# A change to a kernel

A Trainium2 kernel in raw Bass. Each change is traced through the code before it is run; then its result is given, and at the end why.

## The inputs

The reference program's inputs, by name, type and shape:

~~~text
L0_attn_x: float32 [1, 1024, 256]
L0_attn_Wq: float32 [256, 256]
L0_attn_bq: float32 [256]
L0_attn_Wk: float32 [256, 256]
L0_attn_bk: float32 [256]
L0_attn_Wv: float32 [256, 256]
L0_attn_bv: float32 [256]
L0_attn_Wo: float32 [256, 256]
L0_attn_bo: float32 [256]
L0_ffn_gate_w: float32 [16, 256]
L0_ffn_gate_b: float32 [16]
L0_ffn_w1: float32 [16, 176, 256]
L0_ffn_b1: float32 [16, 176]
L0_ffn_w2: float32 [16, 256, 176]
L0_ffn_b2: float32 [16, 256]
L0_ffn_w3: float32 [16, 176, 256]
L0_ffn_b3: float32 [16, 176]
L0_ffn_ws1: float32 [352, 256]
L0_ffn_bs1: float32 [352]
L0_ffn_ws2: float32 [256, 352]
L0_ffn_bs2: float32 [256]
L0_ffn_ws3: float32 [352, 256]
L0_ffn_bs3: float32 [352]
L1_attn_W_qkv: float32 [256, 3072]
L1_attn_W_out: float32 [2048, 256]
L1_attn_s: float32 [1, 8, 4]
L1_ffn_ln1_w: float32 [256]
L1_ffn_ln2_w: float32 [256]
L1_ffn_Wq: float32 [256, 256]
L1_ffn_Wk: float32 [256, 256]
L1_ffn_Wv: float32 [256, 256]
L1_ffn_Wo: float32 [256, 256]
L1_ffn_A: float32 [256, 16]
L1_ffn_B: float32 [16, 1024]
L1_ffn_W_in_base: float32 [1024, 256]
L1_ffn_W_up_base: float32 [1024, 256]
L1_ffn_W_down: float32 [256, 1024]
L2_attn_Wq: float32 [2048, 256]
L2_attn_Wk: float32 [2048, 256]
L2_attn_Wv: float32 [2048, 256]
L2_attn_Wg: float32 [2048, 256]
L2_attn_Wo: float32 [256, 2048]
L2_attn_Ws1: float32 [16, 256]
L2_attn_Ws2: float32 [1024, 16]
L2_attn_bs2: float32 [1024]
L2_attn_g_norm_weight: float32 [128]
L2_ffn_gate: float32 [256, 32]
L2_ffn_gate_up_proj: float32 [32, 256, 192]
L2_ffn_down_proj: float32 [32, 96, 256]
L3_attn_Wq: float32 [256, 256]
L3_attn_Wv: float32 [256, 256]
L3_attn_Wg: float32 [256, 256]
L3_attn_Wo: float32 [256, 256]
L3_attn_beta: float32 [16]
L3_attn_ln_g: float32 [256]
L3_attn_ln_b: float32 [256]
L3_ffn_gate_weight: float32 [16, 256]
L3_ffn_expert_bias: float32 [16]
L3_ffn_gate_proj: float32 [16, 128, 256]
L3_ffn_up_proj: float32 [16, 128, 256]
L3_ffn_down_proj: float32 [16, 256, 128]
L3_ffn_shared_gate: float32 [128, 256]
L3_ffn_shared_up: float32 [128, 256]
L3_ffn_shared_down: float32 [256, 128]
~~~

## The kernel

This version passes the check below. Parts that the changes do not touch are left out, as marked.

~~~python
import numpy as np
import concourse.bass as bass
from concourse import mybir
from contextlib import ExitStack
F32 = mybir.dt.float32
F32R = mybir.dt.float32r
BF16 = mybir.dt.bfloat16
ALU = mybir.AluOpType
ACT = mybir.ActivationFunctionType
AX = mybir.AxisListType
P = 128
T = 1024
D = 256
DC = D // P
HALF = 512
NH = T // HALF
TB = T // P
# ... lines 18 to 21 left out
def half(h):
    return slice(h * HALF, (h + 1) * HALF)
class Core:
    def __init__(self, nc, ctx):
        self.nc = nc
        self.pair = [ctx.enter_context(nc.psum_tensor(f"bank{i}", [P, 2, HALF], F32)) for i in range(4)]
        self.bank = [self.pair[i // 2][:, i % 2, :] for i in range(8)]
        sb = lambda name, shape, dt=F32: ctx.enter_context(nc.sbuf_tensor(name, shape, dt))
# ... lines 30 to 45 left out
def load_inputs(nc, core, x_in, consts):
    x_loaded, c_loaded, made = map(nc.alloc_semaphore, ("x_loaded", "c_loaded", "c_made"))
    with nc.Block() as block:
# ... lines 49 to 58 left out
        def _(pool):
            pool.memset(core.eps5[:, :], 1e-5).then_inc(made, 1)
            pool.memset(core.eps6[:, :], 1e-6).then_inc(made, 1)
            pool.wait_ge(c_loaded, 32)
            pool.tensor_scalar(core.zero_r[:, :], core.ident[:, :], 0.0, None, ALU.mult).then_inc(made, 1)
            pool.tensor_scalar(core.ones_r[:, :], core.ident[:, :], 0.0, 1.0, ALU.mult, ALU.add).then_inc(made, 1)
            pool.tensor_copy(core.ident_b[:, :], core.ident[:, :]).then_inc(made, 1)
            pool.wait_ge(made, 5)
# ... lines 67 to 73 left out
def norm(nc, core, name, src, center, eps, dst=None, gain=None, split=True, shift=None, sync=None, gpsimd=None,
         tensor=None, room=None):
    dst = core.xn if dst is None else dst
    with ExitStack() as ctx:
        sem = lambda n: nc.alloc_semaphore(f"{name}_{n}")
        sb = lambda n, shape, dt=F32: ctx.enter_context(nc.sbuf_tensor(f"{name}_{n}", shape, dt))
# ... lines 80 to 222 left out
def top_mask(dve, link, mask, work, top, n, k):
# ... lines 224 to 227 left out
    link(dve.tensor_scalar(mask, work[:, :, 0:n], 2.9e38, None, ALU.is_ge))
def moe(nc, core, name, w_dram, n_chunks, n_ahead, kind=None, E=16, top_k=0, gate_w=None, bias_row=None, sel_w=None,
# ... lines 230 to 232 left out
    G, U, DN, B, WCOLS = ffn_cols(kc)
    first = shared if routed else n_chunks
    with ExitStack() as ctx:
        sem = lambda n: nc.alloc_semaphore(f"{name}_{n}")
        sb = lambda n, shape, dt=F32: ctx.enter_context(nc.sbuf_tensor(f"{name}_{n}", shape, dt))
# ... lines 238 to 245 left out
        sg = sb("sg", [P, 2, HALF])
        tf = sb("tf", [P, 2, HALF])
        hf = sb("hf", [P, 2, HALF])
        hh = sb("hhi", [P, 2, HALF], F32R)
        hl = sb("hlo", [P, 2, HALF], F32R)
# ... lines 251 to 254 left out
        if routed:
            gate_in, bias_in, sel_in, b2_in = map(sem, ("gate_in", "bias_in", "sel_in", "b2_in"))
            logits_ready, shifted, exp_ready, cw_ready, chain, made, sel_ready = map(
                sem, ("lg", "sh", "ex", "cw", "chain", "made", "sel_ready"))
# ... lines 259 to 265 left out
            mask = sb("mask", [P, TB, E])
# ... lines 267 to 307 left out
        def first_split(pool):
            if routed:
                pool.memset(parts[:, :, :], 0.0).then_inc(made, 1)
                pool.wait_ge(made, 1)
                pool.memset(parts[:, :, 96:97], 1.0).then_inc(made, 1)
# ... lines 313 to 361 left out
        def _(pe):
            def gemm(out, cols, n_k, slot, h):
                n = 0
                for k in range(n_k):
                    c0 = cols + k * P
                    xh = core.xh[:, k, half(h)] if k < DC else z_h[:, half(h)]
                    xl = core.xl[:, k, half(h)] if k < DC else z_l[:, half(h)]
                    for w, x in ((wh, xh), (wl, xh), (wh, xl)):
                        mm = pe.matmul(out[:, :], w[:, slot, c0:c0 + P], x, start=n == 0, stop=n == 3 * n_k - 1)
                        n += 1
                return mm
            def down(k, slot, h):
                pe.wait_ge(hl_ready, k + 1)
                begin = isinstance(k, int) and k < 2
                for m in range(DC):
                    c0 = DN + m * P
                    for n, (w, x) in enumerate(((wh, hh), (wl, hh), (wh, hl))):
                        mm = pe.matmul(acc[m][h][:, :], w[:, slot, c0:c0 + P], x[:, h, :], start=begin and n == 0,
# ... lines 380 to 428 left out
        def _(act):
# ... lines 430 to 460 left out
            def rows(c, i, slot):
# ... lines 462 to 472 left out
            chunks(act, rows)
        @block.vector
        def _(dve):
            n = [0]
            def link(*steps):
                for ins in steps:
                    ins.then_inc(chain, 1)
                n[0] += len(steps)
# ... lines 481 to 500 left out
            def choose_groups():
# ... lines 502 to 514 left out
                m4 = mask[:, :, :].rearrange("p t (g j) -> p t g j", j=E // N_G)
                link(dve.tensor_scalar(gmask[:, :, :], gmask[:, :, :], -1.0, 1.0e30, ALU.add, ALU.mult))
                link(dve.tensor_copy(m4, gm))
                link(dve.tensor_tensor(work[:, :, 0:E], work[:, :, 0:E], mask[:, :, :], ALU.add))
            def choose():
                if kind == "groups":
                    choose_groups()
                top_mask(dve, link, mask[:, :, :], work, top, E, top_k)
            def weigh():
                link(dve.tensor_tensor(pr[:, :, :], pr[:, :, :], mask[:, :, :], ALU.mult))
# ... lines 525 to 532 left out
                dve.wait_ge(made, 2)
                for j in range(3):
                    part = parts[:, :, 32 * j:32 * j + E]
                    link(dve.tensor_copy(part_b[:, :, :], pr[:, :, :]))
                    ins = dve.tensor_copy(part, part_b[:, :, :])
                    if j < 2:
                        link(ins)
                        link(dve.tensor_tensor(pr[:, :, :], pr[:, :, :], part, ALU.subtract))
# ... lines 541 to 562 left out
            def rows(c, i, slot):
# ... lines 564 to 591 left out
            chunks(dve, rows)
# ... lines 593 to 604 left out
def decay_attention(nc, core, w_dram, cols_dram, before):
    with ExitStack() as outer:
# ... lines 607 to 613 left out
        V, Q, G, O = (j * D for j in range(4))
        with ExitStack() as ctx:
            sem = lambda n: nc.alloc_semaphore(f"l3a_{n}")
# ... lines 617 to 624 left out
            def first_loads(sp):
                for j, (part, dram) in enumerate(srcs):
                    sp.dma_start(raw[:, :, part], dram).then_inc(w_in[j], 16)
                    if j == 1:
                        sp.dma_start(cols[:, :, :], cols_dram).then_inc(cols_in, 16)
            def low(pool, j):
                part = srcs[j][0]
                pool.wait_ge(hi, j + 1)
                pool.tensor_tensor(wl[:, :, part], raw[:, :, part], wh[:, :, part].bitcast(F32),
                                   ALU.subtract).then_inc(lo, 1)
            def first_splits(pool):
                for j in range(AHEAD):
                    part = srcs[j][0]
                    pool.wait_ge(w_in[j], 16)
                    core.pool_copy(pool, wh[:, :, part], raw[:, :, part]).then_inc(hi, 1)
# ... lines 640 to 643 left out
            def _(act):
                for j in range(AHEAD, 4):
                    part = srcs[j][0]
                    act.wait_ge(w_in[j], 16)
                    act.activation(wh[:, :, part], raw[:, :, part], ACT.Copy).then_inc(hi, 1)
# ... lines 649 to 659 left out
            def _(pe):
                def project(part, banks, ready):
                    for n in range(DC * NH):
                        m, h = n // NH, n % NH
                        w = slice(part + m * P, part + (m + 1) * P)
# ... lines 665 to 670 left out
                project(Q, lambda n: 4 + n, q_ready)
# ... lines 672 to 675 left out
            def _(dve):
                dve.wait_ge(lam_ready, 1)
                for n in range(DC * NH):
# ... lines 679 to 682 left out
                    dve.tensor_tensor_scan(states[:, m, half(h)], lam[:, m:m + 1].to_broadcast([P, HALF]),
                                           core.bank[n][:, :],
                                           states[:, m, HALF - 1:HALF] if h else 0.0,
# ... lines 686 to 693 left out
        with ExitStack() as ctx:
            sem = lambda n: nc.alloc_semaphore(f"l3o_{n}")
# ... lines 696 to 729 left out
def project(nc, core, name, n_chunks, w_dram, tables, out, biases, v_w, v_bias, v_out, v_heads, v_dim,
# ... lines 731 to 734 left out
    with ExitStack() as ctx:
        sem = lambda n: nc.alloc_semaphore(f"{name}_{n}")
        sb = lambda n, shape, dt=F32: ctx.enter_context(nc.sbuf_tensor(f"{name}_{n}", shape, dt))
        SLOTS = 4
# ... lines 739 to 750 left out
        if rope:
            tab = sb("tab", [P, 2, T])
            swap = sb("swap", [P, 2, HALF])
            t2 = sb("t2", [P, 2, HALF])
# ... lines 755 to 782 left out
        before(sync=first_loads, gpsimd=first_splits)
# ... lines 784 to 925 left out
                        dve.wait_ge(sin_done, k + 3)
                        dve.tensor_tensor(out[:, c, half(h)], core.bank[2 * slot + h][:, :], t2[:, h, :],
                                          ALU.add).then_inc(out_done, 1)
                chunks(dve, turn)
            if vector is not None:
                vector(dve, written)
            if v_bias is not None:
                dve.wait_ge(vb_in, 16)
            for t in range(TB):
                dve.wait_ge(v_ready, t + 1)
                ps = core.bank[t % 4][:, 0:NV].rearrange("p (h d) -> p h d", d=v_dim)
                if v_bias is None:
                    dve.tensor_copy(v_out[:, t, :, 0:v_dim], ps).then_inc(v_read, 1)
                else:
                    dve.tensor_tensor(v_out[:, t, :, 0:v_dim], ps, vb[:, :].rearrange("p (h d) -> p h d", d=v_dim),
                                      ALU.add).then_inc(v_read, 1)
def attend_causal(nc, core, name, qk, v, scale, masks_dram, before, sync, gpsimd):
    QUADS = 4
    UNITS = [(2 * g + b, h) for g in range(2) for h in range(NH) for b in range(2)]
    KEYS_OF = (4, 8)
    K = 64
    NP = 12
    SLOTS = 3
    PLACES = ((0, 2), (1,), (0, 1), (2,))
    steps = [(w, kb) for w, (Q, h) in enumerate(UNITS) for kb in range(KEYS_OF[h])]
    visits = [(w, qb, s) for w, (Q, h) in enumerate(UNITS) for qb in range(4 * h, 4 * h + 4) for s in range(h + 1)]
    LAST_VISIT = [max(x for x, vi in enumerate(visits) if vi[0] == w) for w in range(len(UNITS))]
    LAST_STEP = [max(x for x, st in enumerate(steps) if st[0] == w) for w in range(len(UNITS))]
    def visits_by(g):
        return min(len(visits), (6, 7, 8, 10, 12, 14, 16)[g] if g < 7 else g + 10)
    after = [[] for _ in range(len(steps) + 6)]
    for g in range(len(steps)):
        for x in range(visits_by(g - 1) if g else 4, visits_by(g)):
            after[g].append(("A", x))
            for w in range(1, len(UNITS)):
                if LAST_VISIT[w] == x:
                    after[g + 1].insert(0, ("M", w))
    for w in range(len(UNITS)):
        after[LAST_STEP[w] + 3].append(("D", w))
        after[LAST_STEP[w] + 5].append(("R", w))
    head = [("P", i, c) for i in range(2) for c in range(2)]
    for x in range(4):
        head += [("A", x), ("P", 2 + x // 2, x % 2)]
    head.append(("M", 0))
    FIRST = [e for e in head if e[0] == "P"]
    for Q in range(2, QUADS):
        x = min(x for x, vi in enumerate(visits) if UNITS[vi[0]][0] == Q)
        first = min(g for g in range(len(steps)) if ("A", x) in after[g])
        for i in range(4):
            after[first - 3 + min(i, 2)].append(("P", 2 * Q + i // 2, i % 2))
    placed = [e for e in head if e[0] == "P"] + [e for es in after for e in es if e[0] == "P"]
    after = [[e for k in ("A", "MP", "DR") for e in es if e[0] in k] for es in after]
    order = head + [e for es in after for e in es]
    uses = []
    for e in order:
        if e not in FIRST:
            uses += [("A", e[1], 0), ("A", e[1], 1)] if e[0] == "A" else [e]
    use = {e: u for u, e in enumerate(uses)}
    def width(g):
        w, kb = steps[g]
        h = UNITS[w][1]
        c0 = max(0, (kb - 4 * h) * P)
        return c0, HALF - c0, kb >= 4 * h
    with ExitStack() as ctx:
        sem = lambda n: nc.alloc_semaphore(f"{name}_{n}")
        sb = lambda n, shape, dt=F32: ctx.enter_context(nc.sbuf_tensor(f"{name}_{n}", shape, dt))
        c_in, made, hi, lo = sem("c_in"), sem("made"), sem("hi"), (sem("lo0"), sem("lo1"))
        lo_again, rounded = sem("lo_again"), sem("rounded")
        first_placed = sem("first_placed")
        a_ready, a_read, m_steps, m_added = sem("a_ready"), sem("a_read"), sem("m_steps"), sem("m_added")
        s_ready, p_ready, av_done = sem("s_ready"), sem("p_ready"), sem("av_done")
        ou_done, r_steps, rx_done, on_done = sem("ou"), sem("r_steps"), sem("rx"), sem("on")
        h2 = sb("h2", [P, 2, T], F32R)
        l2 = sb("l2", [P, 2, T], F32R)
        HI = (h2, core.xh)
        LO = (l2, core.xl)
        mk_raw = sb("mk_raw", [P, 2, 2 * P + 64])
        mk = sb("mk", [P, 2, 2 * P + 64], BF16)
        nident = sb("nident", [P, P], F32R)
        put = sb("put", [P, 4, 4, P], F32R)
        one_row = sb("one_row", [P, 1])
        mpos = sb("mpos", [P, 2, 8, P], F32R)
        def masks_in(sp, written):
            sp.dma_start(mk_raw[:, :, :], masks_dram[:, :, 0:2 * P + 64]).then_inc(c_in, 16)
        def high(act, c):
            act.activation(HI[c // 2][:, c % 2, :], qk[:, c, :], ACT.Copy).then_inc(hi, 1)
        def low(eng, c, done):
            eng.wait_ge(hi, c + 1)
            eng.tensor_tensor(LO[c // 2][:, c % 2, :], qk[:, c, :], HI[c // 2][:, c % 2, :].bitcast(F32),
                              ALU.subtract).then_inc(done, 1)
        def first_high(act, written):
            for c in range(2):
                written(act, c)
                high(act, c)
        def first_low(dve, written):
            low(dve, 0, lo[0])
        def constants(pool):
            pool.memset(put[:, :, :, :].bitcast(F32), 0.0).then_inc(made, 1)
            pool.wait_ge(made, 1)
            columns = core.ident[:, :].rearrange("p (n v u) -> p v u n", v=4, u=2)
            for kind, places in enumerate(PLACES):
                rows = put[:, kind, :, :].rearrange("p v (u n) -> p v u n", u=2)
                for s in places:
                    pool.tensor_scalar(rows[:, :, :, 16 * s:16 * s + 16], columns, 1.0, None,
                                       ALU.mult).then_inc(made, 1)
            pool.tensor_tensor(one_row[:, :], core.ident[:, 48:49], core.ident[:, 112:113], ALU.add).then_inc(made, 1)
        def masks(pool, written):
            low(pool, 1, lo_again)
            pool.memset(mpos[:, :, :, :].bitcast(F32), 0.0).then_inc(made, 1)
            pool.wait_ge(c_in, 16)
            pool.tensor_copy(mk[:, :, :], mk_raw[:, :, :]).then_inc(made, 1)
            pool.tensor_scalar(nident[:, :], core.ident[:, :], -1.0, None, ALU.mult).then_inc(made, 1)
        before(constants, sync=masks_in, gpsimd=masks, scalar=first_high, vector=first_low)
        qt = sb("qt", [P, 2 * SLOTS, T], F32R)
        kt = sb("kt", [P, 2 * SLOTS, T], F32R)
        mseg = sb("mseg", [P, 2, 4, 4, 2])
        prob = sb("prob", [P, NP, HALF])
        ou = sb("ou", [P, 2, HALF])
        den = sb("den", [P, 4, 4])
        rx = sb("rx", [P, 4, 4, 32])
        ring = (core.pair[0], core.pair[3])
        block = ctx.enter_context(nc.Block())
        def spare(key):
            if key in FIRST:
                return core.pair[1 + FIRST.index(key) % 2]
            return ring[use[key] % 2]
        def wait_spare(pe, key):
            if key in FIRST:
                if FIRST.index(key) >= 2:
                    pe.wait_ge(rounded, FIRST.index(key) - 1)
                return
            u = use[key] - 2
            if u < 0:
                return
            was = uses[u]
            if was[0] == "A":
                pe.wait_ge(a_read, 2 * was[1] + was[2] + 1)
            elif was[0] == "M":
                pe.wait_ge(m_added, was[1] + 1)
            elif was[0] == "P":
                pe.wait_ge(rounded, placed.index(was) + 1)
            elif was[0] == "D":
                pe.wait_ge(r_steps, 2 * was[1] + 1)
            else:
                pe.wait_ge(on_done, was[1] + 1)
        def seg(x):
            w, qb, s = visits[x]
            diag = s == UNITS[w][1]
            return qb, s, ((qb + 1) * P - s * HALF if diag else HALF), diag
        @block.sync
        def _(sp):
            sync(sp)
        @block.gpsimd
        def _(pool):
            for c in range(2, 4):
                low(pool, c, lo[1])
            gpsimd(pool)
        @block.tensor
        def _(pe):
            def mask(pe, out, kind, c, u):
                rows = slice(64 * u, 64 * u + 64)
                return pe.matmul(out, mk[rows, kind, c * P:(c + 1) * P], mk[rows, kind, 2 * P:2 * P + 64], start=False,
                                 stop=c == 1, tile_position=(64 * u, 0))
            def place(i, c):
                g = i // 4
                wait_spare(pe, ("P", i, c))
                ps = spare(("P", i, c))
                if g:
                    pe.wait_ge(lo[1], c + 1)
                for t in range(NH):
                    pe.matmul(ps[:, t, :], put[:, 2 * c, i % 4, :], HI[g][:, c, half(t)], start=True, stop=False)
                    mm = pe.matmul(ps[:, t, :], put[:, 2 * c + 1, i % 4, :], LO[g][:, c, half(t)], start=False,
                                   stop=True)
                mm.then_inc(first_placed if ("P", i, c) in FIRST else a_ready, 1)
            def maxima(x):
                w = visits[x][0]
                Q, h = UNITS[w]
                qb, s, n, diag = seg(x)
                if h == 0 and qb == 0:
                    pe.wait_ge(rounded, 4 * (Q + 1))
                for p in range(2):
                    wait_spare(pe, ("A", x, p))
                    ps = spare(("A", x, p))
                    for u in range(2):
                        rows = slice(64 * u, 64 * u + K)
                        mm = pe.matmul(ps[:, u, 0:n], qt[rows, 2 * (Q % SLOTS) + p, qb * P:(qb + 1) * P],
                                       kt[rows, 2 * (Q % SLOTS) + p, s * HALF:s * HALF + n], start=True, stop=not diag,
                                       tile_position=(64 * u, 0))
                    if not diag:
                        mm.then_inc(a_ready, 1)
                    elif x < 4:
                        mask_pair(x, p, n)
                if diag and x >= 4:
                    for p in range(2):
                        mask_pair(x, p, n)
            def mask_pair(x, p, n):
                ps = spare(("A", x, p))
                for c in range(2):
                    for u in range(2):
                        mm = mask(pe, ps[:, u, n - P + 64 * c:n - P + 64 * c + 64], 0, c, u)
                mm.then_inc(a_ready, 1)
            def max_rows(w):
                wait_spare(pe, ("M", w))
                pe.wait_ge(m_steps, w + 1)
                ps = spare(("M", w))
                for i in range(8):
                    mm = pe.matmul(ps[:, i // 4, (i % 4) * P:(i % 4 + 1) * P], mpos[:, w % 2, i, :], nident[:, :],
                                   start=True, stop=True)
                mm.then_inc(a_ready, 1)
            def scores(g, p):
                w, kb = steps[g]
                Q, h = UNITS[w]
                c0, n, diag = width(g)
                if kb == 0 and p == 0:
                    pe.wait_ge(m_added, w + 1)
                    pe.wait_ge(rounded, len(FIRST))
                if 4 * g + 2 * p >= 2:
                    pe.wait_ge(p_ready, 4 * g + 2 * p - 1)
                for u in range(2):
                    t = 4 * g + 2 * p + u
                    rows = slice(64 * u, 64 * u + K)
                    mm = pe.matmul(core.bank[2 + t % 3][:, 0:n], kt[rows, 2 * (Q % SLOTS) + p, kb * P:(kb + 1) * P],
                                   qt[rows, 2 * (Q % SLOTS) + p, h * HALF + c0:(h + 1) * HALF], start=True,
                                   stop=not diag, tile_position=(64 * u, 0))
                    if not diag:
                        mm.then_inc(s_ready, 1)
                if diag:
                    for c in range(2):
                        for u in range(2):
                            t = 4 * g + 2 * p + u
                            mm = mask(pe, core.bank[2 + t % 3][:, 64 * c:64 * c + 64], 1, c, u)
                            if c == 1:
                                mm.then_inc(s_ready, 1)
            def values(g):
                w, kb = steps[g]
                Q, h = UNITS[w]
                c0, n, diag = width(g)
                if kb == 0 and w:
                    pe.wait_ge(ou_done, w)
                pe.wait_ge(p_ready, 4 * g + 4)
                for b in range(4):
                    mm = pe.matmul(core.bank[5][32 * b:32 * b + 32, c0:HALF], v[:, kb, 4 * Q + b, :],
                                   prob[:, (4 * g + b) % NP, 0:n], start=kb == 0, stop=kb == KEYS_OF[h] - 1,
                                   skip_group_check=True, tile_position=(0, 32 * b))
                mm.then_inc(av_done, 1)
            def sums(w):
                wait_spare(pe, ("D", w))
                pe.wait_ge(ou_done, w + 1)
                ps = spare(("D", w))
                for b in range(4):
                    mm = pe.transpose(ps[:, 0, b * P:(b + 1) * P], ou[:, w % 2, b * P:(b + 1) * P], core.ident[:, :])
                mm.then_inc(a_ready, 1)
            def inverse(w):
                wait_spare(pe, ("R", w))
                pe.wait_ge(rx_done, w + 1)
                ps = spare(("R", w))
                for b in range(4):
                    mm = pe.transpose(ps[:, 0, b * P:(b + 1) * P], rx[:, b, :, :].rearrange("p a d -> p (a d)"),
                                      core.ident[:, :])
                mm.then_inc(a_ready, 1)
            def others(events):
                for kind, x, *c in events:
                    if kind == "A":
                        maxima(x)
                    elif kind == "M":
                        max_rows(x)
                    elif kind == "D":
                        sums(x)
                    elif kind == "P":
                        place(x, c[0])
                    else:
                        inverse(x)
            others(head)
            for g in range(len(steps) + 6):
                events = [e for e in after[g] if e[0] in "APM"]
                if g < len(steps):
                    scores(g, 0)
                    others(events[:1])
                    scores(g, 1)
                    events = events[1:]
                others(events)
                if 0 < g <= len(steps):
                    values(g - 1)
                others([e for e in after[g] if e[0] in "DR"])
        @block.scalar
        def _(act):
            def rounding(i, c):
                Q = i // 2
                if Q >= SLOTS and i % 2 == 0:
                    act.wait_ge(s_ready, 4 * (LAST_STEP[UNITS.index((Q - SLOTS, 1))] + 1))
                if ("P", i, c) in FIRST:
                    act.wait_ge(first_placed, FIRST.index(("P", i, c)) + 1)
                else:
                    act.wait_ge(a_ready, use["P", i, c] + 1)
                dst = (qt, kt)[c][:, 2 * (Q % SLOTS) + i % 2, :]
                src = spare(("P", i, c)).rearrange("p h q -> p (h q)")
                if c == 0:
                    act.activation(dst, src, ACT.Copy).then_inc(rounded, 1)
                else:
                    act.activation(dst, src, ACT.Identity, bias=one_row[:, :]).then_inc(rounded, 1)
            for kind, i, *c in head:
                if kind == "P":
                    rounding(i, c[0])
            for g in range(len(steps) + 6):
                if g < len(steps):
                    c0, n, diag = width(g)
                    for b in range(4):
                        t = 4 * g + b
                        if t >= NP:
                            act.wait_ge(av_done, (t - NP) // 4 + 1)
                        act.wait_ge(s_ready, t + 1)
                        act.activation(prob[:, t % NP, 0:n], core.bank[2 + t % 3][:, 0:n], ACT.Exp,
                                       scale=scale).then_inc(p_ready, 1)
                if 8 <= g < 10:
                    high(act, g - 6)
                for e in after[g]:
                    if e[0] == "P":
                        rounding(e[1], e[2])
                for w in range(len(UNITS)):
                    if LAST_STEP[w] + 1 == g:
                        act.wait_ge(av_done, g)
                        if w >= 2:
                            act.wait_ge(on_done, w - 1)
                        act.activation(ou[:, w % 2, :], core.bank[5][:, :], ACT.Copy).then_inc(ou_done, 1)
                    if LAST_STEP[w] + 4 == g:
                        act.wait_ge(r_steps, 2 * w + 2)
                        act.activation(rx[:, :, :, :], den[:, :, :].unsqueeze(3).to_broadcast([P, 4, 4, 32]),
                                       ACT.Copy).then_inc(rx_done, 1)
        @block.vector
        def _(dve):
            def maxima(x):
                w = visits[x][0]
                h = UNITS[w][1]
                qb, s, n, diag = seg(x)
                for p in range(2):
                    dve.wait_ge(a_ready, use["A", x, p] + 1)
                    dve.tensor_reduce(mseg[:, w % 2, 2 * p:2 * p + 2, qb % 4, s], spare(("A", x, p))[:, :, 0:n], AX.X,
                                      ALU.max).then_inc(a_read, 1)
                if LAST_VISIT[w] == x:
                    dve.wait_ge(a_read, 2 * x + 2)
                    if w >= 2:
                        dve.wait_ge(m_added, w - 1)
                    out = mpos[:, w % 2, :, 48:P:64].rearrange("p (a b) u -> p a u b", a=2)
                    got = mseg[:, w % 2, :, :, :].rearrange("p (a u) b s -> p a u b s", a=2)
                    for p in range(2):
                        step = dve.tensor_tensor(out[:, p], got[:, p, :, :, 0], got[:, p, :, :, h], ALU.max)
                    step.then_inc(m_steps, 1)
            def add_maxima(w):
                Q, h = UNITS[w]
                dve.wait_ge(a_ready, use["M", w] + 1)
                rows = qt[:, 2 * (Q % SLOTS):2 * (Q % SLOTS) + 2, half(h)]
                dve.tensor_tensor(rows, rows.bitcast(F32), spare(("M", w))[:, :, :], ALU.add).then_inc(m_added, 1)
            def invert(w):
# ... lines 1279 to 1281 left out
                got = spare(("D", w))[:, 0, 16:HALF:32].rearrange("p (b a) -> p b a", b=4)
# ... lines 1283 to 1285 left out
            def scale_products(w):
                Q, h = UNITS[w]
                dve.wait_ge(a_ready, use["R", w] + 1)
                dve.wait_ge(ou_done, w + 1)
                dve.tensor_tensor(qk[:, Q, half(h)], ou[:, w % 2, :], spare(("R", w))[:, 0, :],
# ... lines 1291 to 1296 left out
            for g in range(len(steps) + 6):
# ... lines 1298 to 1307 left out
def attend_window(nc, core, name, qk, k_dram, v, scale, groups, spread_dram, masks_dram, sink, before, sync, gpsimd):
# ... lines 1309 to 1311 left out
    TILES = [(h, kb) for h in range(NH) for kb in range(TB)]
    ROWS = len(TILES) * PER
    NP = 14
# ... lines 1315 to 1322 left out
    MW = 2 * P
    BAND = P + 64
    HI = (slice(0, 64), slice(64, P))
    MR = (slice(64, P), slice(0, 64))
    def segments(n, j):
        each = (3, 3, 2, 2, 2, 2, 2, 0) if n else (0, 0, 3, 3, 4, 4, 2, 0)
        k0 = sum(each[:j])
# ... lines 1330 to 1346 left out
    def sums(t):
        n, r = divmod(t, ROWS)
        i, a = divmod(r, PER)
        h, kb = TILES[i]
        return n * 28 + h * 14 + ((kb - 1) * PER + a + 1 if kb else a + 1)
    with ExitStack() as ctx:
        sem = lambda n: nc.alloc_semaphore(f"{name}_{n}")
        sb = lambda n, shape, dt=F32: ctx.enter_context(nc.sbuf_tensor(f"{name}_{n}", shape, dt))
        c_in, kn_in, prep, keys_out = sem("c_in"), sem("kn_in"), sem("prep"), sem("keys_out")
# ... lines 1356 to 1359 left out
        s_ready, p_ready, av_done, sum_done = sem("s_ready"), sem("p_ready"), sem("av_done"), sem("sum_done")
        ou_done, on_done, den_copied, r_steps, rx_done = sem("ou"), sem("on"), sem("den_copied"), sem("r_steps"), sem("rx")
        spread = sb("spread", [P, TB])
        mk = sb("mk", [P, 2, MW], BF16)
# ... lines 1364 to 1370 left out
        stage = sb("stage", [P, 2, HALF])
        mk_raw = stage[:, 0, 0:2 * MW].rearrange("p (u m) -> p u m", u=2)
# ... lines 1373 to 1377 left out
        def first_in(sp, written):
            sp.dma_start(mk_raw[:, :, :], masks_dram[:, 0:2 * MW].rearrange("p (u m) -> p u m", u=2)).then_inc(c_in, 16)
            sp.dma_start(mk_rows_raw, masks_dram[:, 2 * MW:2 * MW + 3 * P + 64]).then_inc(c_in, 16)
            sp.dma_start(spread[:, :], spread_dram).then_inc(c_in, 16)
            sp.dma_start(sk[:, :], sink.partition_broadcast(P)).then_inc(c_in, 16)
# ... lines 1383 to 1393 left out
        def constants(pool, written):
            pool.wait_ge(c_in, 64)
            pool.tensor_scalar(mk[:, :, :], mk_raw[:, :, :], 1.0, None, ALU.mult).then_inc(prep, 1)
# ... lines 1397 to 1407 left out
        before(sync=first_in, gpsimd=constants, vector=first_keys)
# ... lines 1409 to 1412 left out
        dsum = sb("dsum", [P, HALF])
        prob = sb("prob", [P, 10, HALF])
# ... lines 1415 to 1418 left out
        slot_of = [stage[:, x, :] for x in range(2)] + [prob[:, x, :] for x in range(10)] + [qk[:, NQ + 2, half(x)] for x in range(2)]
# ... lines 1420 to 1429 left out
        def rows_of(n, kind="M"):
            return PER * (n + (n > 0 or kind == "N"))
        def steps_of(n, kind="M"):
# ... lines 1433 to 1453 left out
        def _(sp):
# ... lines 1455 to 1466 left out
            for n in range(BATCHES):
                G = n // 4 + 1
# ... lines 1469 to 1475 left out
        def _(pool):
# ... lines 1477 to 1481 left out
            for n in range(BATCHES):
                for i, (h, kb) in enumerate(TILES):
                    if not kb:
                        continue
                    for a in range(PER):
# ... lines 1487 to 1489 left out
                        first = slot_of[(t - PER) % NP] if kb == 1 else out
                        if kb == 1 and m >= 3:
                            pool.wait_ge(a_ready, use["D", (m - 3) // 2] + 1)
                        if kb > 1:
                            pool.wait_ge(sum_done, sums(t - PER))
                        pool.wait_ge(p_ready, t + 1)
                        pool.tensor_tensor(out, first, slot_of[t % NP], ALU.add).then_inc(sum_done, 1)
            pool.wait_ge(s_ready, ROWS * (BATCHES - 1))
            gpsimd(pool)
        @block.tensor
        def _(pe):
            def maxima(n, k):
                qb, s = SEGS[k]
                G = n // 4
# ... lines 1504 to 1512 left out
                for a in range(PER):
                    mm = pe.matmul(ps[:, a, :], QA[n % 2][HI[a], a, qb * P:(qb + 1) * P],
                                   kn[HI[a], G % 2, a, half(s)], start=True, stop=lo >= hi, tile_position=(64 * a, 0))
                if lo >= hi:
                    mm.then_inc(a_ready, 1)
            def masked(k):
                qb, s = SEGS[k]
                return max((qb + 1) * P - BAND, s * HALF), min((qb + 1) * P, (s + 1) * HALF)
            def mask_maxima(n, k):
# ... lines 1522 to 1526 left out
                for c in range((lo - (qb + 1) * P + BAND) // 64, 3):
                    c0 = (qb + 1) * P - BAND + 64 * c
                    if c0 >= hi:
                        continue
                    for a in range(PER):
                        mm = pe.matmul(ps[:, a, c0 - s * HALF:c0 - s * HALF + 64], mk_rows[HI[a], c * P:(c + 1) * P],
                                       mk_rows[HI[a], 3 * P:3 * P + 64], start=False, stop=c0 + 64 == hi,
                                       tile_position=(64 * a, 0))
                mm.then_inc(a_ready, 1)
            def max_rows(n, kind="M"):
# ... lines 1537 to 1539 left out
                for a in range(PER):
                    mm = pe.matmul(ps[MR[a], 0, 0:P], mpos[:, a, :].bitcast(F32), nident[:, :], start=True, stop=True,
                                   tile_position=(0, 64 - 64 * a))
                mm.then_inc(a_ready, 1)
            def scores(n, i, a):
                h, kb = TILES[i]
                G = n // 4
# ... lines 1547 to 1559 left out
                if t >= 3:
                    pe.wait_ge(p_ready, t - 2)
                keys = slice(kb * P, (kb + 1) * P)
                lo, hi = max(kb * P, h * HALF), min(kb * P + BAND, (h + 1) * HALF)
                pe.matmul(bank[:, :], kn[:, G % 2, a, keys], QA[n % 2][:, a, half(h)], start=True, stop=False)
                mm = pe.matmul(bank[:, :], k1[:, a, keys], ql[:, n % 2, a, half(h)], start=False, stop=lo >= hi)
                if lo < hi:
                    mm = pe.matmul(bank[:, lo - h * HALF:hi - h * HALF], core.ident_b[:, :],
                                   mk[:, 0, lo - kb * P:hi - kb * P], start=False, stop=True)
                mm.then_inc(s_ready, 1)
            def values(n, j):
                for i in (2 * j, 2 * j + 1):
                    h, kb = TILES[i]
                    for a in range(PER):
                        t = tile(n, i, a)
                        if kb == 0 and a == 0 and 2 * n + h:
                            pe.wait_ge(ou_done, 2 * n + h)
                        pe.wait_ge(p_ready, t + 1)
                        pe.matmul(core.bank[5][64 * a:64 * a + 64, :], v[:, kb, 2 * (n // 4) + a, :],
                                  slot_of[t % NP], start=kb == 0, stop=kb == TB - 1, skip_group_check=True,
                                  tile_position=(0, 64 * a)).then_inc(av_done, 1)
            def sums_over_keys(n):
# ... lines 1582 to 1584 left out
                for a in range(PER):
                    for h in range(NH):
                        r = 32 * (2 * a + h)
                        mm = pe.matmul(ps[r:r + 32, 0, :], ones, sum_of[(2 * n + h) % 3][:, a, :], start=True,
                                       stop=True, tile_position=(0, r))
# ... lines 1590 to 1613 left out
            for n in range(BATCHES + 1):
                for j in range(len(TILES) // 2):
                    pairs = list(segments(n, j)) if n + 1 < BATCHES else []
                    if j == 0 and 0 < n and (n % 4 == 0 or n == BATCHES):
                        values(n - 1, 7)
                    if n < BATCHES:
# ... lines 1620 to 1630 left out
                        if j:
                            values(n, j - 1)
                        elif 0 < n and n % 4:
                            values(n - 1, 7)
# ... lines 1635 to 1642 left out
        def _(act):
# ... lines 1644 to 1648 left out
            def queries_high(n):
                for a in range(PER):
                    act.wait_ge(q_in[a], 64 * (n + 1))
                    if n >= 2:
                        act.wait_ge(s_ready, ROWS * (n - 1))
                    act.activation(QA[n % 2][:, a, :], st_q[:, a, :], ACT.Copy).then_inc(q_hi, 1)
            def keys_again(G):
                act.wait_ge(kn_steps, 4 * G + 4)
                if G:
                    act.wait_ge(s_ready, ROWS * 4 * G)
                act.activation(k1[HI[0], 0, :], kn[HI[0], G % 2, 0, :].bitcast(F32), ACT.Copy).then_inc(k1_act, 1)
            def weights(n, i, a):
                t = tile(n, i, a)
                if t >= NP:
                    act.wait_ge(av_done, t - NP + 1)
                    act.wait_ge(sum_done, sums(t - NP))
                act.wait_ge(s_ready, t + 1)
                act.activation(slot_of[t % NP], core.bank[2 + t % 3][:, :], ACT.Exp, scale=scale).then_inc(p_ready, 1)
# ... lines 1667 to 1706 left out
        def _(dve):
            def split_keys(G, a):
                dve.wait_ge(kn_in, 128 * (G - 1) + 64 * a + 64)
                if G >= 2:
                    dve.wait_ge(s_ready, ROWS * 4 * (G - 1))
# ... lines 1712 to 1715 left out
            def keys_again(G):
                dve.wait_ge(s_ready, ROWS * 4 * G)
# ... lines 1718 to 1724 left out
            def row_maxima(n, kind="M"):
                b = blocks(n, kind)
                count = b.stop - b.start
                dve.wait_ge(a_read, len(SEGS) * (n + 1) if n or kind == "N" else sum(len(g) for g in HEAD))
# ... lines 1729 to 1765 left out
            for n in range(BATCHES + 1):
                G = n // 4 + 1
# ... lines 1768 to 1792 left out
def out_product(nc, core, name, on, n_chunks, w_dram, bias, dst, add_x, before, room=None):
    with ExitStack() as ctx:
        sem = lambda n: nc.alloc_semaphore(f"{name}_{n}")
        sb = lambda n, shape, dt=F32: ctx.enter_context(nc.sbuf_tensor(f"{name}_{n}", shape, dt))
        SLOTS = 4 if n_chunks == 4 else 2
# ... lines 1798 to 1823 left out
        before(sync=first_loads, gpsimd=first_splits)
# ... lines 1825 to 1899 left out
def state_attention(nc, core, a):
# ... lines 1901 to 1923 left out
    bank_of, nth, emptying, before = {}, {}, {}, {}
# ... lines 1925 to 1935 left out
    with ExitStack() as ctx:
        sem = lambda n: nc.alloc_semaphore("l2a_" + n)
        sb = lambda n, shape, dt=F32: ctx.enter_context(nc.sbuf_tensor("l2a_" + n, shape, dt))
# ... lines 1939 to 1970 left out
        qt = sb("qt", [P, 2, 2, T])
# ... lines 1972 to 1980 left out
        sq = sb("sq", [P, 2, HALF])
        rope = sb("rope", [P, 3, HALF])
# ... lines 1983 to 2039 left out
        def _(pe):
# ... lines 2041 to 2068 left out
            def values(p, i):
                if p not in PAIRS:
                    return
                pe.wait_ge(vg_lo, p + 1)
                for j in range(2):
                    key = ("vg", p, i, j)
                    tok = slice((2 * i + j) * P, (2 * i + j + 1) * P)
                    opens(pe, key)
                    gemm3(pe, bank(key)[:, :], [core.xh[:, k, tok] for k in range(DC)],
                          [core.xl[:, k, tok] for k in range(DC)], [vgh[:, k, :] for k in range(DC)],
                          [vgl[:, k, :] for k in range(DC)]).then_inc(full[bank_of[key]], 1)
# ... lines 2080 to 2089 left out
            def turn_keys(p, a_, h):
# ... lines 2091 to 2093 left out
                turn(("tk", p, a_, h), lambda b: qt[:, a_, 1, (4 * h + b) * P:(4 * h + b + 1) * P])
            def scores(p, a_, h):
# ... lines 2096 to 2100 left out
                for b in range(4):
                    tok = slice((4 * h + b) * P, (4 * h + b + 1) * P)
                    mm = pe.matmul(bank(key)[:, b * P:(b + 1) * P], qt[:, a_, 1, tok], qt[:, a_, 0, tok], start=True,
                                   stop=True)
                mm.then_inc(full[bank_of[key]], 1)
            def key_states(p, h):
# ... lines 2107 to 2113 left out
                for t in range(4 * h, min(4 * h + 4, TB - 1)):
                    for a_ in range(2):
                        c0 = (t % 4) * P + 64 * a_
                        mm = pe.matmul(bank(key)[:, c0:c0 + 64], ktm[:, a_, t, :], estm[:, t, 64 * a_:64 * a_ + 64],
                                       start=True, stop=True)
                mm.then_inc(full[bank_of[key]], 1)
            def slot_sums(p, h):
# ... lines 2121 to 2126 left out
                for t in range(4 * h, 4 * h + 4):
                    for a_ in range(2):
                        out = bank(key)[64 * a_:64 * a_ + 64, (t % 4) * P:(t % 4 + 1) * P]
                        mm = pe.matmul(out, estm[:, t, 64 * a_:64 * a_ + 64], atw[:, t, a_, :], start=True,
                                       stop=t == 0, tile_position=(0, 64 * a_))
                        if t:
                            mm = pe.matmul(out, s1[:, t, a_, :], qt[:, a_, 0, t * P:(t + 1) * P], start=False,
                                           stop=True, tile_position=(0, 64 * a_))
# ... lines 2135 to 2140 left out
            def value_states(p, h):
# ... lines 2142 to 2146 left out
                for t in range(4 * h, min(4 * h + 4, TB - 1)):
                    for a_ in range(2):
                        mm = pe.matmul(bank(key)[64 * a_:64 * a_ + 64, (t % 4) * P:(t % 4 + 1) * P],
                                       estm[:, t, 64 * a_:64 * a_ + 64], v[:, t, a_, :], start=True, stop=True,
                                       tile_position=(0, 64 * a_))
# ... lines 2152 to 2157 left out
            def weights(p, h):
# ... lines 2159 to 2164 left out
                for b in range(4):
                    tok = slice((4 * h + b) * P, (4 * h + b + 1) * P)
                    for a_ in range(2):
                        r = slice(64 * a_, 64 * a_ + 64)
                        mm = pe.matmul(bank(keys[a_])[:, b * P:(b + 1) * P], es[r, p % 2, tok], pb[r, tok],
                                       start=True, stop=True, tile_position=(64 * a_, 0))
                        if b == 3:
                            mm.then_inc(full[bank_of[keys[a_]]], 1)
            def outputs(p, h):
# ... lines 2174 to 2180 left out
                for b in range(4):
# ... lines 2182 to 2185 left out
                    for a_ in range(2 if t else 0):
                        r = slice(64 * a_, 64 * a_ + 64)
                        mm = pe.matmul(bank(keys[a_])[:, b * P:(b + 1) * P], pb[r, t * P:(t + 1) * P], s2[r, t, :],
                                       start=False, stop=True, tile_position=(64 * a_, 0))
# ... lines 2190 to 2209 left out
            for p in range(-1, len(PAIRS)):
# ... lines 2211 to 2217 left out
                values(p, 0)
# ... lines 2219 to 2222 left out
                values(p, 1)
# ... lines 2224 to 2227 left out
                values(p, 2)
# ... lines 2229 to 2232 left out
                values(p, 3)
# ... lines 2234 to 2264 left out
        def _(act):
# ... lines 2266 to 2308 left out
            def root_of_half(h):
                act.wait_ge(mean_sq, 2 * LAST + h + 2)
                part = norm_f[:, tiles(h), :]
                act.activation(part, part, ACT.Sqrt, scale=1.0 / DK).then_inc(rooted, 1)
# ... lines 2313 to 2422 left out
        def _(pool):
# ... lines 2424 to 2450 left out
            def mask_scores(p, a_, h):
# ... lines 2452 to 2454 left out
                part = atw[:, tiles(h), a_, :]
                pool.affine_select(part, part, [[0, 4], [1, P]], ALU.is_ge, 0.0, base=0,
                                   channel_multiplier=-1).then_inc(at_ready, 1)
            def mask_weights(p, h, a_):
# ... lines 2459 to 2461 left out
                part = atw[:, tiles(h), a_, :]
                pool.affine_select(part, part, [[0, 4], [1, P]], ALU.is_ge, 0.0, base=0,
                                   channel_multiplier=-1).then_inc(w2_ready, 1)
            def scale_out(p, h, a_):
# ... lines 2466 to 2472 left out
                part = og[:, tiles(h), a_, :]
                pool.tensor_tensor(part, part, norm_f[:, tiles(h), a_].unsqueeze(2).to_broadcast([P, 4, DK]),
# ... lines 2475 to 2510 left out
        def _(dve):
# ... lines 2512 to 2610 left out
            def rotate(p, c, h):
# ... lines 2612 to 2617 left out
                dve.tensor_tensor(qt[:, c // 2, c % 2, half(h)], bank(key)[:, :], rope[:, k % 3, :],
# ... lines 2619 to 2643 left out
            def mean_squares_of_half(h):
                part = tiles(h)
# ... lines 2646 to 2650 left out
                dve.scalar_tensor_tensor(norm_f[:, part, :], rs[:, part, :], DK * 1e-5, ss[:, part, :], ALU.mult,
# ... lines 2652 to 2754 left out
        before=lambda **ahead: norm(nc, core, "n3f", core.x, True, core.eps5, **ahead))
# ... lines 2756 to 2760 left out
        before=lambda **ahead: norm(nc, core, "n2f", core.x, True, core.eps5, **ahead))
# ... lines 2762 to 2765 left out
def small_attention(nc, core, name, a, key, on, dst, tables, v_bias, add_x, before, added=None):
# ... lines 2767 to 2809 left out
def low_rank(nc, core, attn, a_dram, z_h, z_l, sync, gpsimd):
    with ExitStack() as ctx:
        sem = lambda n: nc.alloc_semaphore("lr_" + n)
        sb = lambda n, shape, dt=F32: ctx.enter_context(nc.sbuf_tensor("lr_" + n, shape, dt))
# ... lines 2814 to 2865 left out
        before=lambda **ahead: norm(nc, core, "n0f", core.x, True, core.eps5, **ahead))
def program(nc, a, stages=("0a", "0f", "1a", "1f", "2a", "2f", "3")):
    with ExitStack() as ctx:
        core = Core(nc, ctx)
# ... lines 2870 to 2923 left out
def lay_out(inp):
# ... lines 2925 to 2973 left out
    rows = lambda h0, h1: np.concatenate([h0 * 64 + np.arange(32), h1 * 64 + np.arange(32),
                                          h0 * 64 + 32 + np.arange(32), h1 * 64 + 32 + np.arange(32)])
    cols = [rows(8 * g + m, 8 * g + 4 + m) for g in range(4) for m in range(4)]
    cols += [2048 + rows(2 * g, 2 * g + 1) for g in range(4)]
# ... lines 2978 to 2996 left out
    E, H = 16, 176
# ... lines 2998 to 3028 left out
    E, H = 32, 96
# ... lines 3030 to 3038 left out
    E, H = 16, 128
# ... lines 3040 to 3058 left out
~~~

## The check

Each version is built for the chip and then run in the instruction-level simulator with its race detector on. The run must end, and the outputs must be finite and agree with the reference within bounds. A version can fail by a data race, a semaphore race, a deadlock, NaN or inf, wrong values, a read of memory that it has not written, or a refusal by the build. The simulator fills memory that was never written with NaN and refuses most reads of bytes that still belong to an earlier tile. The race detector takes semaphore waits and drains, with what follows from them, as order. Queue order serves between TensorE's matmuls and transposes, except in the row-tile case below; on another engine it does not order a compute instruction's write after an earlier compute instruction's read, whatever the distance. It also counts as data races, when nothing orders them, two engines on one PSUM bank and 32-partition quadrant, reads included; two matmuls from different row tiles of one tiling mode into one bank and quadrant; and two Pool instructions in which different Q7 cores both read or both write the same 16 partitions, the cores being counted from each operand's start partition. A wait on an engine's compute instruction covers its earlier compute instructions. Most reads of SBUF or PSUM bytes last written under another tensor's name are refused, padding included.

## Change 1, to the kernel above

~~~diff
--- before.py
+++ after.py
@@ -991,6 +991,7 @@
         sb = lambda n, shape, dt=F32: ctx.enter_context(nc.sbuf_tensor(f"{name}_{n}", shape, dt))
         c_in, made, hi, lo = sem("c_in"), sem("made"), sem("hi"), (sem("lo0"), sem("lo1"))
         lo_again, rounded = sem("lo_again"), sem("rounded")
+        later_cut = sem("later_cut")
         first_placed = sem("first_placed")
         a_ready, a_read, m_steps, m_added = sem("a_ready"), sem("a_read"), sem("m_steps"), sem("m_added")
         s_ready, p_ready, av_done = sem("s_ready"), sem("p_ready"), sem("av_done")
@@ -999,14 +1000,14 @@
         l2 = sb("l2", [P, 2, T], F32R)
         HI = (h2, core.xh)
         LO = (l2, core.xl)
-        mk_raw = sb("mk_raw", [P, 2, 2 * P + 64])
-        mk = sb("mk", [P, 2, 2 * P + 64], BF16)
+        mk_raw = sb("mk_raw", [P, 2 * P + 64])
+        mk = sb("mk", [P, 2 * P + 64], BF16)
         nident = sb("nident", [P, P], F32R)
         put = sb("put", [P, 4, 4, P], F32R)
         one_row = sb("one_row", [P, 1])
         mpos = sb("mpos", [P, 2, 8, P], F32R)
         def masks_in(sp, written):
-            sp.dma_start(mk_raw[:, :, :], masks_dram[:, :, 0:2 * P + 64]).then_inc(c_in, 16)
+            sp.dma_start(mk_raw[:, :], masks_dram[:, 0, 0:2 * P + 64]).then_inc(c_in, 16)
         def high(act, c):
             act.activation(HI[c // 2][:, c % 2, :], qk[:, c, :], ACT.Copy).then_inc(hi, 1)
         def low(eng, c, done):
@@ -1033,7 +1034,7 @@
             low(pool, 1, lo_again)
             pool.memset(mpos[:, :, :, :].bitcast(F32), 0.0).then_inc(made, 1)
             pool.wait_ge(c_in, 16)
-            pool.tensor_copy(mk[:, :, :], mk_raw[:, :, :]).then_inc(made, 1)
+            pool.tensor_copy(mk[:, :], mk_raw[:, :]).then_inc(made, 1)
             pool.tensor_scalar(nident[:, :], core.ident[:, :], -1.0, None, ALU.mult).then_inc(made, 1)
         before(constants, sync=masks_in, gpsimd=masks, scalar=first_high, vector=first_low)
         qt = sb("qt", [P, 2 * SLOTS, T], F32R)
@@ -1068,6 +1069,8 @@
                 pe.wait_ge(r_steps, 2 * was[1] + 1)
             else:
                 pe.wait_ge(on_done, was[1] + 1)
+        def cuts(g):
+            return 2 * sum(width(s)[2] for s in range(g))
         def seg(x):
             w, qb, s = visits[x]
             diag = s == UNITS[w][1]
@@ -1079,12 +1082,21 @@
         def _(pool):
             for c in range(2, 4):
                 low(pool, c, lo[1])
-            gpsimd(pool)
+            for g in range(len(steps)):
+                if g == LAST_STEP[1] + 1:
+                    gpsimd(pool)
+                if not width(g)[2]:
+                    continue
+                for p in range(2):
+                    pool.wait_ge(p_ready, 4 * g + 2 * p + 2)
+                    part = prob[:, (4 * g + 2 * p) % NP:(4 * g + 2 * p) % NP + 2, 0:P]
+                    pool.affine_select(part, part, [[0, 2], [1, P]], ALU.is_ge, 0.0, base=0,
+                                       channel_multiplier=-1).then_inc(later_cut, 1)
         @block.tensor
         def _(pe):
-            def mask(pe, out, kind, c, u):
+            def mask(pe, out, c, u):
                 rows = slice(64 * u, 64 * u + 64)
-                return pe.matmul(out, mk[rows, kind, c * P:(c + 1) * P], mk[rows, kind, 2 * P:2 * P + 64], start=False,
+                return pe.matmul(out, mk[rows, c * P:(c + 1) * P], mk[rows, 2 * P:2 * P + 64], start=False,
                                  stop=c == 1, tile_position=(64 * u, 0))
             def place(i, c):
                 g = i // 4
@@ -1122,7 +1134,7 @@
                 ps = spare(("A", x, p))
                 for c in range(2):
                     for u in range(2):
-                        mm = mask(pe, ps[:, u, n - P + 64 * c:n - P + 64 * c + 64], 0, c, u)
+                        mm = mask(pe, ps[:, u, n - P + 64 * c:n - P + 64 * c + 64], c, u)
                 mm.then_inc(a_ready, 1)
             def max_rows(w):
                 wait_spare(pe, ("M", w))
@@ -1144,18 +1156,9 @@
                 for u in range(2):
                     t = 4 * g + 2 * p + u
                     rows = slice(64 * u, 64 * u + K)
-                    mm = pe.matmul(core.bank[2 + t % 3][:, 0:n], kt[rows, 2 * (Q % SLOTS) + p, kb * P:(kb + 1) * P],
-                                   qt[rows, 2 * (Q % SLOTS) + p, h * HALF + c0:(h + 1) * HALF], start=True,
-                                   stop=not diag, tile_position=(64 * u, 0))
-                    if not diag:
-                        mm.then_inc(s_ready, 1)
-                if diag:
-                    for c in range(2):
-                        for u in range(2):
-                            t = 4 * g + 2 * p + u
-                            mm = mask(pe, core.bank[2 + t % 3][:, 64 * c:64 * c + 64], 1, c, u)
-                            if c == 1:
-                                mm.then_inc(s_ready, 1)
+                    pe.matmul(core.bank[2 + t % 3][:, 0:n], kt[rows, 2 * (Q % SLOTS) + p, kb * P:(kb + 1) * P],
+                              qt[rows, 2 * (Q % SLOTS) + p, h * HALF + c0:(h + 1) * HALF], start=True, stop=True,
+                              tile_position=(64 * u, 0)).then_inc(s_ready, 1)
             def values(g):
                 w, kb = steps[g]
                 Q, h = UNITS[w]
@@ -1163,6 +1166,8 @@
                 if kb == 0 and w:
                     pe.wait_ge(ou_done, w)
                 pe.wait_ge(p_ready, 4 * g + 4)
+                if diag:
+                    pe.wait_ge(later_cut, cuts(g) + 2)
                 for b in range(4):
                     mm = pe.matmul(core.bank[5][32 * b:32 * b + 32, c0:HALF], v[:, kb, 4 * Q + b, :],
                                    prob[:, (4 * g + b) % NP, 0:n], start=kb == 0, stop=kb == KEYS_OF[h] - 1,
~~~

### Trace

1. The diff, in order.
   - A semaphore `later_cut` is added.
   - `mk_raw` and `mk` lose their leading 2 and become [P, 320]. `masks_in` loads only `masks_dram[:, 0, 0:320]`, and the Pool copy in `masks` follows the new shape.
   - `cuts(g)` counts two per diagonal step before g.
   - The Pool block keeps its two `low` calls. A loop over all steps follows, holding `gpsimd(pool)` at `LAST_STEP[1] + 1` and an in-place `affine_select` on two `prob` slots per pair of a diagonal step.
   - `mask` loses `kind`, and `mask_pair` follows.
   - `scores` loses its mask matmuls, and every score matmul closes its group and increments `s_ready`.
   - `values` waits for `later_cut`.

2. The schedule. `UNITS` is (0,0), (1,0), (0,1), (1,1), (2,0), (3,0), (2,1), (3,1). With `KEYS_OF = (4, 8)` the units have 4, 4, 8, 8, 4, 4, 8, 8 steps, 48 in all. `LAST_STEP` is 3, 7, 15, 23, 27, 31, 39, 47. `width(g)` marks a step diagonal when `kb >= 4 * h`, so steps 0 to 7 are all diagonal. In unit 2, steps 8 to 11 are not, and 12 to 15 are.

3. Mask shapes. Are all readers of `mk` changed? `mask` reads `mk[rows, c * P:(c + 1) * P]` for c = 0, 1 and `mk[rows, 256:320]`, inside 320 columns. `mk_raw` is written by the DMA, and Pool waits `c_in` 16 before the copy, which is the full count. The only caller left is `mask_pair`, with the new signature. The shapes agree.

4. Score groups. For g = 0, p = 0, u = 0, 1 the banks are 2 and 3; for p = 1, t = 2, 3 give banks 4 and 2. The two row tiles of one pair never share a bank. `s_ready` rises once per t in order, as act's `s_ready, t + 1` expects. For a diagonal step the count was also one per t, so no wait loses its increment.

5. The cut itself. `prob` holds keys on partitions and queries along the free axis, and the diagonal block is its first 128 columns, because c0 is `(kb - 4 * h) * P`. The predicate is query index minus partition >= 0, which keeps keys at or before the query. Slots for g = 0 are 0:2 and 2:4. For g = 2 they are 8:10 and 10:12, and for g = 3 they are 0:2 and 2:4 again. `(4g + 2p) % 12` is even, at most 10, so the slice never wraps. The operand is F32 in SBUF, which Pool may access, and `affine_select` in place on Pool with the same pattern form already stands in `mask_scores`. Value and shape are right.

6. Order around `prob`. Pool waits `p_ready >= 4g + 2p + 2`, so both exponentials have landed. PE waits `later_cut >= cuts(g) + 2`: at g = 0 that is 2, at g = 7 it is 16, at g = 12 (first diagonal of unit 2) it is 18. Pool's increments come in the same order. Act reuses slot 0 at t = 12 after `av_done >= 1`, whose matmul followed the `later_cut` wait, so act's write comes after Pool's write as well. No race appears on the slots.

7. When can Pool reach the first cut? This is the question left by the retained lines ahead of the loop:
   `for c in range(2, 4): low(pool, c, lo[1])`.
   `low` begins with `eng.wait_ge(hi, c + 1)`, so Pool first needs `hi >= 3`, then `hi >= 4`.

8. Who increments `hi`? Only `high`. `first_high` calls it for c = 0 and 1, which makes 2. The other call is in the scalar block, `if 8 <= g < 10: high(act, g - 6)`, so the third increment is issued on act at g = 8, after the four exponentials of step 8. The scalar block is printed whole, and `hi` is allocated here. The left-out lines of this function that could touch engines lie in the vector block; nothing printed hands `hi` to them.

9. What does act need to get to g = 8? Its queue is FIFO. At step 8, b = 3 it waits `s_ready >= 36`; already at g = 2 it waits `s_ready >= 9`, which is issued by `scores(2, 0)`.

10. What does PE do before `scores(2, 0)`? Its loop at g = 1 runs `scores(1, 0)`, the first event, `scores(1, 1)`, any further events, then `values(0)` because `0 < g`. `values(0)` has diag true, and it waits `later_cut >= cuts(0) + 2 = 2`. At that point the t = 0 to 7 scores have been issued, and `s_ready` can reach at most 8. Waits execute in queue order, so PE issues nothing beyond this one.

11. The loop of waits. PE in `values(0)` needs two `later_cut` increments from Pool. Pool stands at `hi >= 3`, ahead of its loop. Act must pass g = 8 to make `hi` 3, but stops at g = 2, b = 0 on `s_ready >= 9`, with `s_ready` at 8. PE would supply that only after `values(0)`. Pool waits on act, act on PE, PE on Pool. Before the change nothing PE did in steps 0 to 8 waited for these Pool instructions; `lo[1]` is waited for only in `place` with `g = i // 4` nonzero, for the later quads.

12. Could anything let it through? Lowering by a schedule is not possible: all three queues are fixed in program order, and the counts do not depend on timing. `later_cut` has no other incrementer. The hook `gpsimd(pool)` comes at g = 8, after the point where Pool is stuck, so its unseen waits do not matter.

13. Remaining places. `mk` shrinks, so space only falls. The operands are legal by step 5, and no race or unwritten read was found ahead of the stall. Vector-side maxima use `mask_pair`, which keeps its matmuls and its `a_ready` increment.

14. Weighing. The slot order, the predicate and the counts all close. The one fault is the position of the cuts behind the two deferred `low` calls, and it is met in the first unit on every schedule. The forecast is a hang: PE at `later_cut >= 2`, Pool at `hi >= 3`, act at `s_ready >= 9`.

Verdict before the run: it deadlocks (chance of passing: 3 in 100).

### Result

The version produced NaN or inf.

~~~text
NonfiniteError: dt.float32@bank1_set:[[1024, 128], [1, 512]]_acted has 2 nonfinite elements, 0.0030517578125%
~~~

## Trying a fix

The message names an activation result on `bank1`, which is `core.pair[1]`; 512 columns per partition give 65536 elements, of which 2 is 0.00305%. `scores` no longer masks, while `mask_pair` still keeps later keys out of the maxima. A later key's score can therefore exceed the subtracted maximum until `ACT.Exp` overflows; the `affine_select` to 0.0 comes after that. Dropping the score masks set it off. Taking maxima over later keys would instead underflow the allowed weights. The repair must cut before the exponential: Pool cannot read PSUM, so act copies the block into `prob`, Pool fills later keys with -1.0e30, and act exponentiates in place. The stall of trace steps 7 to 11 stands behind this fault, so the `low` calls move behind the first eight cuts.

~~~diff
--- before.py
+++ after.py
@@ -992,5 +992,5 @@
         c_in, made, hi, lo = sem("c_in"), sem("made"), sem("hi"), (sem("lo0"), sem("lo1"))
         lo_again, rounded = sem("lo_again"), sem("rounded")
-        later_cut = sem("later_cut")
+        later_cut, copied = sem("later_cut"), sem("copied")
         first_placed = sem("first_placed")
         a_ready, a_read, m_steps, m_added = sem("a_ready"), sem("a_read"), sem("m_steps"), sem("m_added")
@@ -1081,15 +1081,15 @@
         @block.gpsimd
         def _(pool):
-            for c in range(2, 4):
-                low(pool, c, lo[1])
             for g in range(len(steps)):
                 if g == LAST_STEP[1] + 1:
+                    for c in range(2, 4):
+                        low(pool, c, lo[1])
                     gpsimd(pool)
                 if not width(g)[2]:
                     continue
                 for p in range(2):
-                    pool.wait_ge(p_ready, 4 * g + 2 * p + 2)
+                    pool.wait_ge(copied, 2 * cuts(g) + 2 * p + 2)
                     part = prob[:, (4 * g + 2 * p) % NP:(4 * g + 2 * p) % NP + 2, 0:P]
-                    pool.affine_select(part, part, [[0, 2], [1, P]], ALU.is_ge, 0.0, base=0,
+                    pool.affine_select(part, part, [[0, 2], [1, P]], ALU.is_ge, -1.0e30, base=0,
                                        channel_multiplier=-1).then_inc(later_cut, 1)
         @block.tensor
@@ -1240,6 +1240,17 @@
                             act.wait_ge(av_done, (t - NP) // 4 + 1)
                         act.wait_ge(s_ready, t + 1)
-                        act.activation(prob[:, t % NP, 0:n], core.bank[2 + t % 3][:, 0:n], ACT.Exp,
-                                       scale=scale).then_inc(p_ready, 1)
+                        if not diag:
+                            act.activation(prob[:, t % NP, 0:n], core.bank[2 + t % 3][:, 0:n], ACT.Exp,
+                                           scale=scale).then_inc(p_ready, 1)
+                            continue
+                        act.activation(prob[:, t % NP, 0:P], core.bank[2 + t % 3][:, 0:P],
+                                       ACT.Copy).then_inc(copied, 1)
+                        if n > P:
+                            act.activation(prob[:, t % NP, P:n], core.bank[2 + t % 3][:, P:n], ACT.Exp, scale=scale)
+                        if b % 2:
+                            act.wait_ge(later_cut, cuts(g) + b // 2 + 1)
+                            for s in (t - 1, t):
+                                act.activation(prob[:, s % NP, 0:P], prob[:, s % NP, 0:P], ACT.Exp,
+                                               scale=scale).then_inc(p_ready, 1)
                 if 8 <= g < 10:
                     high(act, g - 6)
~~~

Every exponential now sees an allowed score or -1.0e30, so none overflows. Each diagonal pair makes two `copied` increments and one `later_cut`; `p_ready` still rises once per t, after all reads of that bank. Pool passes eight cuts before needing `hi` 3 and 4, and `place` first needs `lo[1]` at g = 12. The risks are one more semaphore and the unseen waits of `gpsimd(pool)`, which now stand ahead of later cuts; both look small. Chance of passing: 85 in 100.

The patched version passed the check.

The run confirms that the patched version passes; it was not run on a chip. The patch cures the overflow and keeps the Pool cut, but makes act wait for Pool within each diagonal pair. "Pool passes eight cuts", like "the first eight cuts" before it, is false: it is eight steps, sixteen `affine_select` calls. No run tested the moved `low` calls alone. The `later_cut` wait in `values` is now redundant, since `p_ready` implies it.

## Why change 1 failed

The deciding rule comes from the stated check: a version fails by NaN or inf. The message names an activation's result, so one that a later instruction would overwrite counts too. A maximum taken over allowed keys bounds only allowed scores. Before the change, the mask matmuls added to every diagonal score bank ahead of `s_ready`, so `ACT.Exp` never met an unmasked later key. Whether a chip's output would suffer is unclear: the infinity lies where the cut would write 0.0.

The trace in hindsight. Step 5 went wrong: it ended "Value and shape are right" after testing the predicate, the slots and the operand, but not the size of the exponentials that the cut would find. Step 4 listed the removed matmuls for their increments and never for the values they bounded. How large the overflow would be depends on inputs and `scale`, which are not printed.

Step 14's "The one fault" is therefore false, and so is its forecast of a hang as the result: `values(0)` waits for `p_ready` 4 ahead of `later_cut`, so act runs step 0's exponentials before PE is held there.

The wait cycle of steps 7 to 11 recounts correctly: `later_cut` 2, `hi` 3, `s_ready` 9. On the printed lines it would follow, but no run showed it. The patched version keeps the cut loop and the wait in `values`, and breaks the cycle by placing both `low` calls at g = 8, behind the cuts of steps 0 to 7. Those cuts then need nothing from `hi`.

To carry over. When a mask moves from before an exponential to after it, check that no score that is exponentiated can exceed the subtracted maximum by enough to overflow; a masked maximum bounds only allowed keys, and in this check an infinity in an activation's result counts even if a later instruction would overwrite it.
